# A change to a kernel

A Trainium2 kernel in raw Bass. Each change is traced through the code before it is run; then its result is given, and at the end why.

## The inputs

The reference program's inputs, by name, type and shape:

~~~text
L0_attn_x: float32 [4, 1024, 256]
L0_attn_W0: float32 [256, 256]
L0_attn_A_init: float32 [256, 8]
L0_attn_B_init: float32 [8, 256]
L0_attn_log_lr: float32 [256]
L0_attn_Wq: float32 [256, 256]
L0_attn_Wk: float32 [256, 256]
L0_attn_Wv: float32 [256, 256]
L0_attn_Wo: float32 [256, 256]
L0_attn_Wg: float32 [256, 256]
L0_attn_ln_g: float32 [256]
L0_attn_ln_b: float32 [256]
L0_attn_ls_g: float32 [256]
L0_ffn_gate_w: float32 [16, 256]
L0_ffn_Wg: float32 [16, 512, 256]
L0_ffn_Wu: float32 [16, 512, 256]
L0_ffn_Wd: float32 [16, 256, 512]
L0_ffn_Ws_g: float32 [512, 256]
L0_ffn_Ws_u: float32 [512, 256]
L0_ffn_Ws_d: float32 [256, 512]
L1_attn_gamma: float32 [256]
L1_attn_beta: float32 [256]
L1_attn_Wq: float32 [256, 1024]
L1_attn_Wkv: float32 [256, 2048]
L1_attn_Wo: float32 [1024, 256]
L1_ffn_Wr: float32 [8, 256]
L1_ffn_br: float32 [8]
L1_ffn_Wl1: float32 [8, 256, 1024]
L1_ffn_bl1: float32 [8, 1024]
L1_ffn_Wl2: float32 [8, 512, 256]
L1_ffn_bl2: float32 [8, 256]
L1_ffn_biases_N: float32 [8]
~~~

## The kernel

This version passes the check below. Parts that the changes do not touch are left out, as marked.

~~~python
from contextlib import ExitStack
import numpy as np
import concourse.bass as bass
from concourse import mybir
F32 = mybir.dt.float32
F32R = mybir.dt.float32r
I32 = mybir.dt.int32
U32 = mybir.dt.uint32
ALU = mybir.AluOpType
ACT = mybir.ActivationFunctionType
AX = mybir.AxisListType.X
ds = bass.ds
P = 128
B, T, C = 4, 1024, 256
N = B * T
NT = N // P
KC = C // P
CH = 512
NCH = N // CH
TC = CH // P
RANK = 8
EPS = 1e-5
ONE = 1
# ... lines 24 to 26 left out
HEADS, DH = 16, 64
INNER = HEADS * DH
PAIRS = HEADS // 2
TB = T // P
# ... lines 31 to 36 left out
class Steps:
    def __init__(self, eng, sem, per_turn=None):
        self.eng, self.sem, self.per_turn = eng, sem, per_turn
# ... lines 40 to 48 left out
    def wait(self):
        at = self.base + self.k
        self.eng.wait_ge(self.sem, (at if self.turn is None else self.turn * self.per_turn + at) + ONE)
class Scope:
# ... lines 53 to 55 left out
    def sb(self, name, cols, dt=F32, rows=P):
        return self.ctx.enter_context(self.nc.sbuf_tensor(f"{self.name}_{name}", [rows, cols], dt))
    def banks(self):
        ps = self.ctx.enter_context(self.nc.psum_tensor(f"{self.name}_ps", [P, 8 * CH], F32))
        self.all_banks = ps[:, :]
        return [ps[:, i * CH:(i + 1) * CH] for i in range(8)]
    def sem(self, name, software=False):
        assert not self.started
        self.from_one.append(not software)
        self.held.append(self.nc.alloc_semaphore(f"{self.name}_{name}"))
        return self.held[-1]
    def start(self):
        self.started = True
        engines = (self.nc.gpsimd, self.nc.vector, self.nc.scalar, self.nc.tensor, self.nc.sync)
        for i, sem in enumerate(x for x, one in zip(self.held, self.from_one) if one):
# ... lines 71 to 76 left out
    def sems(self, name, n=2, software=False):
        return [self.sem(f"{name}{i}", software) for i in range(n)]
# ... lines 79 to 82 left out
class Norm:
# ... lines 84 to 103 left out
    def invert(self, dve, st):
        dve.wait_ge(self.std_ready, 1 + ONE)
        st.done(dve.reciprocal(self.rstd[:, :], self.std[:, :]))
        st.wait()
        st.done(dve.tensor_tensor(out=self.t[:, :], in0=self.var[:, :], in1=self.rstd[:, :], op=ALU.mult))
        st.wait()
        st.done(dve.tensor_tensor(out=self.t[:, :], in0=self.t[:, :], in1=self.rstd[:, :], op=ALU.mult))
        st.wait()
        st.done(dve.tensor_scalar(self.t[:, :], self.t[:, :], -0.5, 1.5, ALU.mult, ALU.add))
        st.wait()
        st.done(dve.tensor_tensor(out=self.rstd[:, :], in0=self.rstd[:, :], in1=self.t[:, :], op=ALU.mult))
        st.wait()
def normalize(nc, name, d, first):
    with ExitStack() as ctx:
# ... lines 118 to 121 left out
        ident = s.sb("ident", P)
        gate_w = s.sb("gate_w", KC * n_exp)
        gain, off = s.sb("gain", KC), s.sb("off", KC)
        nx, nh = Norm(s, "nx"), Norm(s, "nh")
        logT = s.sb("logT", N, rows=n_exp)
        xT = d.xnT if first else None
        turned = [s.sb(f"turned{u}", KC * CH) for u in range(2)]
# ... lines 129 to 132 left out
        ps = s.banks()
        consts = s.sem("consts")
# ... lines 135 to 147 left out
        with nc.Block() as block:
            @block.sync
            def _(sp):
# ... lines 151 to 184 left out
            def _(dve):
# ... lines 186 to 213 left out
                with dve.Fori(0, H) as i:
                    st.loop(i, 2 * 2 * TC)
                    for u in range(2):
                        dve.wait_ge(turned_ps[u], KC * i + ONE)
                        dve.wait_ge(stored[u], 16 * i + ONE)
                        for t in range(TC):
                            at = i * (2 * TC) + (u * TC + t)
# ... lines 221 to 225 left out
                        for t in range(TC):
                            at = i * (2 * TC) + (u * TC + t)
# ... lines 228 to 238 left out
                with dve.Fori(0, H) as i:
                    st.loop(i, 2 * TC)
                    for u in range(2):
                        dve.wait_ge(turned_ps[u], KC * H + KC * i + ONE)
                        dve.wait_ge(stored[u], 16 * H + ONE)
                        for t in range(TC):
                            at = i * (2 * TC) + (u * TC + t)
# ... lines 246 to 251 left out
            def _(pe):
# ... lines 253 to 261 left out
                with pe.Fori(0, H) as i:
                    for u in range(2):
# ... lines 264 to 266 left out
                        for c in range(KC):
                            src = turned[u][:, c * CH:(c + 1) * CH]
# ... lines 269 to 275 left out
            def _(act):
# ... lines 277 to 295 left out
                with act.Fori(0, H) as i:
                    for u in range(2):
                        if not first:
                            act.wait_ge(stored[u], 16 * H + 16 * KC * i + ONE)
                        for c in range(KC):
                            act.wait_ge(turned_ps[u], KC * H + KC * i + c + 1 + ONE)
                            dst = d.hT[:, ds(i * (2 * CH) + c * N + u * CH, CH)] if first else turned[u][:, c * CH:(c + 1) * CH]
# ... lines 303 to 305 left out
def first_layer(nc, d):
    with ExitStack() as ctx:
        s = Scope(nc, "l0", ctx)
        wq, wk, wv, wg, w0 = (s.sb(x, KC * C) for x in ("wq", "wk", "wv", "wg", "w0"))
        wo = s.sb("wo", KC * C)
# ... lines 311 to 313 left out
        pos = s.sb("pos", T)
        ones = s.sb("ones", CH)
        sg, su, sd = s.sb("sg", KC * F0), s.sb("su", KC * F0), s.sb("sd", KF * C)
        ident = s.sb("ident", P)
        row0 = s.sb("row0", 1, rows=B * E0)
# ... lines 319 to 330 left out
        ps = s.banks()
        consts, router_in = s.sem("consts"), s.sem("router_in")
# ... lines 333 to 343 left out
        N_CONST = 15
        s.start()
        with nc.Block() as block:
            @block.sync
            def _(sp):
# ... lines 349 to 367 left out
            def _(pe):
                pe.wait_ge(router_in, 32 + ONE)
                for t in range(NT):
                    b, j = t // TB, t % TB
                    at = (j * B + b) * E0
# ... lines 373 to 445 left out
            def _(act):
# ... lines 447 to 479 left out
            def _(dve):
# ... lines 481 to 505 left out
                with dve.Fori(0, HB) as i:
                    st.loop(i, 2 * (2 * 3 + 4 * KC) + KC)
                    for u in range(2):
# ... lines 509 to 512 left out
                        def pick(r):
                            st.done(dve.max(best[:, :], work[:, :]))
                            st.wait()
                            at = i * 32 + (u * 2 + r) * 8
# ... lines 517 to 560 left out
                        for j in range(2):
                            dve.wait_ge(o_ps, 2 * g + j + 1 + ONE)
                            half = xr[u][:, j * 2 * C:(j + 1) * 2 * C]
# ... lines 564 to 574 left out
def experts(nc, d):
    with ExitStack() as ctx:
        s = Scope(nc, "ex", ctx)
        wg, wu, wd = ([s.sb(f"{n}{u}", w) for u in range(2)] for n, w in (("wg", KC * F0), ("wu", KC * F0), ("wd", KF * C)))
        ident = s.sb("ident", P)
# ... lines 580 to 585 left out
        ps = s.banks()
        consts, picked, go, added = s.sem("consts"), s.sem("picked"), s.sem("go"), s.sem("added")
        w_in, gathered, scattered = s.sems("w_in"), s.sems("gathered", software=True), s.sems("scattered", software=True)
        t_ps, xt_done, ffn_ps, gel_done, hid_done, dn_ps, eo_done = (s.sem(x) for x in ("t_ps", "xt_done", "ffn_ps", "gel_done", "hid_done", "dn_ps", "eo_done"))
        HE = E0 // 2
        s.start()
        with nc.Block() as block:
            @block.sync
            def _(sp):
                sp.dma_start(ident[:, :], d.ident).then_inc(consts, 16)
                def load(e, u):
                    sp.dma_start(wg[u][:, :], d.w["eg"][ds(e * P, P), :]).then_inc(w_in[u], 16)
                    sp.dma_start(wu[u][:, :], d.w["eu"][ds(e * P, P), :]).then_inc(w_in[u], 16)
                    sp.dma_start(wd[u][:, :], d.w["ed"][ds(e * P, P), :]).then_inc(w_in[u], 16)
# ... lines 600 to 607 left out
            def _(pool):
                by_expert = d.slot_row[:, :].rearrange("p (b e) -> p b e", b=B)
                def gather(i, u):
                    if not isinstance(i, int):
                        pool.wait_ge(scattered[u], 16 * B * i)
                    pool.tensor_copy(rows[u][:, :].unsqueeze(2), by_expert[:, :, ds(i * 2 + u, 1)]).then_inc(picked, 1)
                    pool.wait_ge(picked, i * 2 + u + 1 + ONE)
                    pool.wait_ge(t_ps, KC * 2 * i + ONE)
                    pool.sem_inc(go, 1)
                    for b in range(B):
                        pool.indirect_dma_start(out=xg[u][:, b * C:(b + 1) * C], out_offset=None, in_=d.xn["n0"],
                                                in_offset=bass.IndirectOffsetOnAxis(ap=rows[u][:, b:b + 1], axis=0)).then_inc(gathered[u], 16)
                def scatter(i, u):
# ... lines 621 to 623 left out
                    pool.sem_inc(added, 1)
# ... lines 625 to 640 left out
            def _(pe):
# ... lines 642 to 649 left out
                def expert(i, u, follow):
                    e = i * 2 + u
                    pe.wait_ge(xt_done, KC * (e + 1) + ONE)
                    pe.wait_ge(w_in[u], 48 * (i + 1) + ONE)
# ... lines 654 to 668 left out
                pe.wait_ge(consts, 16 + ONE)
# ... lines 670 to 676 left out
            def _(act):
                def turned(e, u):
                    for c in range(KC):
                        act.wait_ge(t_ps, KC * e + c + 1 + ONE)
                        act.activation(xT[u][c][:, :], ps[c], ACT.Copy).then_inc(xt_done, 1)
# ... lines 682 to 694 left out
            def _(dve):
                with dve.Fori(0, HE) as i:
                    for u in range(2):
                        e = i * 2 + u
                        for f in range(KF):
                            dve.wait_ge(gel_done, KF * e + f + 1 + ONE)
                            dve.tensor_tensor(out=hid[f][:, :], in0=gel[f % 2][:, :], in1=ps[3 + 2 * (f % 2)], op=ALU.mult).then_inc(hid_done, 1)
                        dve.wait_ge(added, e + ONE)
                        for b in range(B):
                            if b % 2 == 0:
                                dve.wait_ge(dn_ps, 2 * e + b // 2 + 1 + ONE)
                            dve.tensor_scalar(eo[u][:, b * C:(b + 1) * C], ps[6 + b // 2][:, (b % 2) * C:(b % 2 + 1) * C],
                                              d.slot_w[:, ds(b * E0 + e, 1)], None, ALU.mult).then_inc(eo_done, 1)
RING = 3
UNITS = 2 * TB
LAG = 4
# ... lines 711 to 759 stand in the diff
        s = Scope(nc, "at", ctx)
        h = s.sb("h", KC * T)
        w = [s.sb(f"w{u}", KC * QKV) for u in range(2)]
# ... lines 763 to 795 stand in the diff
        def run(eng, act_on, end=lambda b: None):
            act_on(FIRST_PLAN[0], -1, -1, 1)
            with eng.Fori(0, B - 1) as b:
                with eng.Fori(0, PAIRS // 2) as i:
                    for u in range(2):
                        act_on(BOTH[0], b * PAIRS + (i * 2 + u), i * 2 + u, u)
                end(b)
            it = (B - 1) * PAIRS
            with eng.Fori(0, PAIRS // 2 - 1) as i:
                for u in range(2):
                    act_on(BOTH[0], i * 2 + (it + u), i * 2 + u, u)
            act_on(BOTH[0], it + PAIRS - 2, PAIRS - 2, 0)
            act_on(LAST[0], it + PAIRS - 1, PAIRS - 1, 1)
            end(B - 1)
        def ring_uses(plan, it):
# ... lines 811 to 832 stand in the diff
                            sp.wait_ge(qkv_read, (b * PAIRS + (i * 2 + u + 1)) * TB + ONE)
                            sp.dma_start(w[u][:, :], d.w["qkv"][ds(i * (2 * P) + (2 + u) * P, P), :]).then_inc(w_in[u], 16)
# ... lines 835 to 848 stand in the diff
                sp.wait_ge(slots_zeroed, 16 * ZERO_PARTS + ONE)
# ... lines 850 to 919 stand in the diff
                                last = pe.matmul(ring[bank][:, t * C:(t + 1) * C], oT[:, (2 * n + t) * P:(2 * n + t + 1) * P],
                                                 wo[:, ds(pr * C, C)] if not isinstance(pr, int) else wo[:, pr * C:(pr + 1) * C],
                                                 start=True, stop=True)
                            last.then_inc(full[bank], 1)
# ... lines 924 to 969 stand in the diff
                            act.activation(oT[:, n * QW:(n + 1) * QW], ps[6][:, 0:QW], ACT.Copy).then_inc(o_done, 1)
                run(act, act_on)
            @block.gpsimd
# ... lines 973 to 997 stand in the diff
                    for x in range(RING):
                        if isinstance(b, int):
                            dve.wait_ge(read[x], (B * PAIRS - 1) * R_PAIR + R_FIRST + used(LAST[1], x) + ONE)
                        else:
                            dve.wait_ge(read[x], (b + 1) * (PAIRS * R_PAIR) + R_FIRST + ONE)
                    dve.wait_ge(slots_zeroed, 16 * ZERO_PARTS + ONE)
                    dve.wait_ge(y_out, b * 16 + ONE)
                    dve.tensor_copy(y_stage[:, :], y[:, :]).then_inc(y_staged, 1)
                    dve.wait_ge(y_staged, b + 1 + ONE)
                    dve.memset(y[:, :], 0.0).then_inc(y_zero, 1)
                    dve.wait_ge(y_zero, b + 2 + ONE)
# ... lines 1009 to 1036 stand in the diff
                                              in0=ring[bank][:, 0:4 * DH].rearrange("p (m e c) -> p m e c", m=2, e=2),
                                              in1=cos[:, n * 2 * DH:(n + 1) * 2 * DH].rearrange("p (m c) -> p m c", m=2).unsqueeze(2).to_broadcast([P, 2, 2, DH]),
                                              op=ALU.mult)
                            dve.tensor_tensor(out=t2[n % 2][:, :].rearrange("p (m h c) -> p m h c", m=4, h=2),
                                              in0=ring[bank][:, 0:4 * DH].rearrange("p (m h c) -> p m h c", m=4, h=2)[:, :, ::-1, :],
                                              in1=sin[:, n * 4 * DH:(n + 1) * 4 * DH].rearrange("p (m h c) -> p m h c", m=4, h=2),
                                              op=ALU.mult).then_inc(qkv_read, 1)
# ... lines 1044 to 1050 stand in the diff
                            dve.wait_ge(full[bank], r + use // RING + 1 + ONE)
                            part_y = y[:, n * 2 * C:(n + 1) * 2 * C]
                            dve.tensor_tensor(out=part_y, in0=part_y, in1=ring[bank], op=ALU.add).then_inc(read[bank], 1)
                dve.wait_ge(y_zero, 1 + ONE)
                run(dve, act_on, end)
def route(nc, d):
    with ExitStack() as ctx:
        s = Scope(nc, "rt", ctx)
        W = NT * E1
        ident, before, ones = s.sb("ident", P), s.sb("before", P), s.sb("ones", P)
        logT = s.sb("logT", N, rows=E1)
        br, bias, rank = s.sb("br", E1), s.sb("bias", E1), s.sb("rank", E1)
# ... lines 1063 to 1073 left out
        ps = s.banks()
        consts, log_in, xn_in = s.sem("consts"), s.sem("log_in"), s.sem("xn_in")
        tok_ps, less_max, expd, masks, counted, steps, slots_done = (s.sem(x) for x in (
            "tok_ps", "less_max", "expd", "masks", "counted", "steps", "slots_done"))
        sent = s.sem("sent", software=True)
# ... lines 1079 to 1085 left out
        with nc.Block() as block:
            @block.sync
            def _(sp):
                sp.dma_start(logT[:, :], d.logT["n1"]).then_inc(log_in, 16)
                for dst, src in ((ident, d.ident), (before, d.before), (br, d.w["br"]), (bias, d.w["bias"]), (rank, d.rank), (tile_no, d.tile_no)):
                    sp.dma_start(dst[:, :], src).then_inc(consts, 16)
                sp.dma_start(tiles(xn[:, :], NT), d.xn["n1"].rearrange("(t p) c -> p t c", p=P)).then_inc(xn_in, 16)
                for dst, src in ((d.moe_ident, d.ident), (d.moe_w1, d.w["w1"]), (d.moe_w2, d.w["w2"]), (d.moe_b1, d.w["bl1"]), (d.moe_b2, d.w["bl2"])):
                    sp.dma_start(dst[:, :], src).then_inc(d.moe_in, 16)
            @block.gpsimd
            def _(pool):
# ... lines 1097 to 1104 left out
            def _(pe):
                pe.wait_ge(log_in, 16 + ONE)
                pe.wait_ge(consts, 16 * 6 + ONE)
# ... lines 1108 to 1112 left out
                pe.matmul(ps[2][:, 0:W], ones[:, :], both[:, :], start=True, stop=True).then_inc(counted, 1)
            @block.scalar
            def _(act):
                act.wait_ge(less_max, 1 + ONE)
                act.activation(w[:, :], w[:, :], ACT.Exp).then_inc(expd, 1)
            @block.vector
            def _(dve):
# ... lines 1120 to 1124 left out
                dve.wait_ge(consts, 16 * 6 + ONE)
# ... lines 1126 to 1129 left out
                dve.tensor_tensor(out=te(w), in0=te(sc), in1=bcast(top[:, :], E1), op=ALU.subtract).then_inc(less_max, 1)
# ... lines 1131 to 1178 left out
def moe(nc, d):
    with ExitStack() as ctx:
        s = Scope(nc, "moe", ctx)
        w1, w2, b1, b2, ident, consts = d.moe_w1, d.moe_w2, d.moe_b1, d.moe_b2, d.moe_ident, d.moe_in
# ... lines 1183 to 1187 left out
        ps = s.banks()
        x_in, y_out = s.sems("x_in"), s.sems("y_out")
        xt_ps, xt_done, a_ps, b_ps, a_read, silu_done, b_read, hid_done, ht_ps, ht_done, y_ps, y_done = (s.sem(x) for x in (
# ... lines 1191 to 1203 left out
        with nc.Block() as block:
            @block.sync
            def _(sp):
# ... lines 1207 to 1223 left out
            def _(pe):
# ... lines 1225 to 1231 left out
                def step(j, u, first, last_one):
                    e = expert_of(pe, j)
                    e_before = None if first else expert_of(pe, j - 1)
                    def half(o, bank, signal):
# ... lines 1236 to 1269 left out
            def _(act):
# ... lines 1271 to 1288 left out
            def _(dve):
# ... lines 1290 to 1295 left out
                def step(j, u, first, last):
                    e = expert_of(dve, j)
                    dve.wait_ge(a_ps, j + 1 + ONE)
                    dve.tensor_tensor(out=gate[u][:, :], in0=ps[2 * u], in1=b1[:, ds(e * (2 * H1), H1)], op=ALU.add).then_inc(a_read, 1)
                    dve.wait_ge(b_ps, j + 1 + ONE)
                    dve.tensor_tensor(out=up[u][:, :], in0=ps[2 * u + 1], in1=b1[:, ds(e * (2 * H1) + H1, H1)], op=ALU.add).then_inc(b_read, 1)
# ... lines 1302 to 1309 left out
def combine(nc, d):
    with ExitStack() as ctx:
# ... lines 1312 to 1314 left out
        loaded, z_done, th_done, out_done, stored = (s.sems(x) for x in ("loaded", "z_done", "th_done", "out_done", "stored"))
        gathered = s.sems("gathered", software=True)
        steps = s.sem("steps")
        s.start()
        with nc.Block() as block:
            @block.gpsimd
            def _(pool):
                for g in range(NCH):
# ... lines 1323 to 1325 left out
                    for t in range(TC):
                        for k in range(TOP):
                            at = k * NT + g * TC + t
                            pool.indirect_dma_start(out=y[u][k][:, t * C:(t + 1) * C], out_offset=None, in_=d.yd,
                                                    in_offset=bass.IndirectOffsetOnAxis(ap=d.tok_slot[:, at:at + 1], axis=0)).then_inc(gathered[u], 16)
            @block.sync
            def _(sp):
# ... lines 1333 to 1343 left out
            def _(act):
# ... lines 1345 to 1349 left out
            def _(dve):
# ... lines 1351 to 1376 left out
def build(nc, d):
    def scratch(name, shape):
        return nc.dram_tensor(name, shape, F32, kind="Internal").ap()
# ... lines 1380 to 1382 left out
    d.hT1 = scratch("hT1_cols", [C, N])
# ... lines 1384 to 1395 left out
    with ExitStack() as kept:
# ... lines 1397 to 1399 left out
        with ExitStack() as weights:
# ... lines 1401 to 1403 left out
            d.moe_in = k.sem("loaded")
# ... lines 1405 to 1408 left out
def kernel(**inputs):
# ... lines 1410 to 1415 left out
        return np.concatenate([cols(m) for m in a], 1)
# ... lines 1417 to 1428 left out
        "br": every(f1["br"]), "bias": every(f1["biases_N"]),
    }
    three = (a1["Wq"], a1["Wkv"][:, :INNER], a1["Wkv"][:, INNER:])
    w["qkv"] = np.concatenate([cols(np.concatenate([m[:, p * 2 * DH:(p + 1) * 2 * DH] for m in three], 1)) for p in range(PAIRS)])
    freq = (1.0 / 10000.0 ** (np.arange(0, DH, 2, dtype=np.float32) / DH)).astype(np.float32)
    angle = (np.arange(T, dtype=np.float32)[:, None] * freq[None]).astype(np.float64)
    def rotary(lo, hi, heads):
        head = np.concatenate([lo, hi], 1)
        return each([np.concatenate([head * SCALE] * heads + [head] * heads, 1)[t * P:(t + 1) * P] for t in range(TB)]).astype(np.float32)
    tables = {
        "ident": np.eye(P, dtype=np.float32),
# ... lines 1440 to 1446 stand in the diff
    }
    nc = bacc.Bacc("TRN2", target_bir_lowering=False, num_devices=1)
    arrays = {}
    def given(name, a):
        arrays["in_" + name] = a = np.ascontiguousarray(a)
        return nc.dram_tensor("in_" + name, list(a.shape), mybir.dt.from_np(a.dtype), kind="ExternalInput").ap()
    d = Arrays()
    d.x = given("x", a0["x"].reshape(N, C))
    d.w = {n: given("w_" + n, a) for n, a in w.items()}
    d.gate_w = {"n0": given("gate_w", cols(f0["gate_w"].T)), "n1": given("Wr", cols(f1["Wr"].T))}
# ... lines 1457 to 1463 stand in the diff
    r = run_bass_kernel_spmd(nc, [arrays], core_ids=[0])
    return r.results[0]["out"].reshape(B, T, C)
~~~

## The check

Each version is built for the chip and then run in the instruction-level simulator with its race detector on. The run must end, and the outputs must be finite and agree with the reference within bounds. A version can fail by a data race, a semaphore race, a deadlock, NaN or inf, wrong values, a read of memory that it has not written, or a refusal by the build. The simulator fills memory that was never written with NaN and refuses most reads of bytes that still belong to an earlier tile.

## Change 1, to the kernel above

~~~diff
--- before.py
+++ after.py
@@ -711,49 +711,50 @@
 QW = 2 * P
 BF16 = mybir.dt.bfloat16
 def pair_plan(now, follow):
-    plan, x = [], 0
+    plan = []
     def add(*event):
         plan.append(event)
-    def turned_operands(count):
-        nonlocal x
-        for _ in range(count if follow else 0):
-            add("X", x)
-            x += 1
     if now:
-        for n in range(LAG, UNITS + LAG):
-            if follow and n - LAG < TB:
-                add("A", n - LAG)
-            add("T", n - LAG)
-            if n < UNITS:
-                add("S", n)
-            elif follow and n < UNITS + 2:
-                add("N", n - UNITS)
-            if (n - LAG) // 2 >= 4:
-                add("U", n - LAG)
-            more = 2 if 10 <= n < 16 else 0
-            turned_operands(more // 2)
-            if n % 4 == 0 and n > 4:
-                add("V", n // 4 - 2)
-            if n % 4 == 3 and n > 7:
-                add("W", n // 4 - 2)
-            turned_operands(more // 2)
-        if follow:
-            add("N", 2)
-        add("V", 3)
-        if follow:
-            add("N", 3)
-        add("W", 3)
+        for t in range(TB):
+            if t + 1 < TB:
+                add("R", t + 1)
+            elif follow:
+                add("Q", 0)
+            if follow:
+                add("A", t)
+            for j in range((t + 2) // 2):
+                add("T", (t, j))
+            if t + 2 < TB:
+                add("S", t + 2)
+            elif follow:
+                add("N", t + 2 - TB)
+            if t < 2:
+                add("Y", t)
+            if t in (4, 5) and follow:
+                add("X", t - 4)
+            if t + 2 < TB:
+                add("E", t + 2)
+            elif follow:
+                add("F", t + 2 - TB)
+            if t % 2 == 0 and t >= 2:
+                add("W", t // 2 - 1)
+            if t % 2 == 1:
+                add("V", t // 2)
+        add("W", TB // 2 - 1)
     else:
         for n in range(TB):
             add("A", n)
-        turned_operands(12)
-        for n in range(LAG):
-            add("N", n)
-    assert x == (12 if follow else 0)
-    out, ring = [], 0 if now else 1
+            if n in (4, 5):
+                add("X", n - 4)
+        add("N", 0)
+        add("F", 0)
+        add("N", 1)
+        add("F", 1)
+        add("Q", 0)
+    out, ring = [], 0 if now else 2
     for kind, n in plan:
         out.append((kind, n, ring))
-        ring += kind in "TUXWA"
+        ring += kind in "TXYWA"
     return out, ring
 def attention(nc, d):
     with ExitStack() as ctx:
@@ -763,33 +764,33 @@
         wo = s.sb("wo", PAIRS * C)
         cos, sin = s.sb("cos", TB * 2 * DH), s.sb("sin", TB * 4 * DH)
         ident = s.sb("ident", P)
-        ident_b, mask_b = s.sb("ident_b", P, BF16), s.sb("mask_b", P, BF16)
-        mask = s.sb("mask", P)
-        t1, t2, rot = ([s.sb(f"{n}{j}", 4 * DH) for j in range(2)] for n in ("t1", "t2", "rot"))
-        parts = s.sb("parts", TB * 12 * DH)
-        qT = [[s.sb(f"qT{u}{e}", T, F32R) for e in range(2)] for u in range(2)]
-        kT = [[[s.sb(f"kT{u}{e}{o}", T, F32R) for o in range(2)] for e in range(2)] for u in range(2)]
+        ident2, mask2 = s.sb("ident2", 2 * P), s.sb("mask2", 2 * P)
+        ident_b, mask_b = s.sb("ident_b", 2 * P, BF16), s.sb("mask_b", 2 * P, BF16)
+        t1, t2 = ([s.sb(f"{n}{j}", 4 * DH) for j in range(2)] for n in ("t1", "t2"))
+        rot = s.sb("rot", TB * 4 * DH)
+        qT, kT = ([s.sb(f"{n}{u}", T) for u in range(2)] for n in ("qT", "kT"))
         v = [s.sb(f"v{u}", TB * 2 * DH) for u in range(2)]
         p = [s.sb(f"p{j}", T) for j in range(LAG)]
-        pT = [[s.sb(f"pT{j}{e}", (j + 1) * 2 * QW) for e in range(2)] for j in range(4)]
+        pT = [s.sb(f"pT{j}", (j + 1) * 4 * QW) for j in range(4)]
         nmax, rsum = s.sb("nmax", UNITS), s.sb("rsum", UNITS)
         oT = s.sb("oT", T)
         y, y_stage = s.sb("y", TB * C), s.sb("y_stage", TB * C)
         ps = s.banks()
         ring = [ps[4], ps[5], ps[7]]
-        def scores(n):
-            at = n % 2 * 2 * CH
-            return s.all_banks[:, at:at + (n // 2 + 1) * P]
+        def scores(t, e):
+            return s.all_banks[:, e * 2 * CH:e * 2 * CH + (t + 1) * P]
         consts, bf_done = s.sem("consts"), s.sem("bf_done")
-        h_in, y_out = s.sem("h_in"), s.sem("y_out")
+        h_in, h_ready = s.sems("h_in"), s.sems("h_ready")
+        y_out = s.sem("y_out")
         w_in = s.sems("w_in")
-        qkv_read, rot_done, hi_done, lo_done = (s.sem(x) for x in ("qkv_read", "rot_done", "hi_done", "lo_done"))
+        qkv_read, rot_done = s.sem("qkv_read"), s.sem("rot_done")
         s_ps, max_done, exp_done, inv_done, norm_done = (s.sem(x) for x in ("s_ps", "max_done", "exp_done", "inv_done", "norm_done"))
         full, read = s.sems("full", RING), s.sems("read", RING)
         o_ps, o_done = s.sem("o_ps"), s.sem("o_done")
         y_staged, y_zero = s.sem("y_staged"), s.sem("y_zero")
         zeros_made, slots_zeroed = s.sem("zeros_made"), s.sem("slots_zeroed")
         ZERO_PARTS = SLOTS * C // (P * TB * C)
+        N_CONST = 6
         FIRST_PLAN, BOTH, LAST = pair_plan(False, True), pair_plan(True, True), pair_plan(True, False)
         R_FIRST, R_PAIR = FIRST_PLAN[1] // RING, BOTH[1] // RING
         assert BOTH[1] % RING == 0 and FIRST_PLAN[1] % RING == 0
@@ -811,22 +812,24 @@
             return 0 if plan is FIRST_PLAN[0] else it * R_PAIR + R_FIRST
         def used(turns, bank):
             return (turns + RING - 1 - bank) // RING
-        def part(t, m, o):
-            return parts[:, ((t * 4 + m) * 3 + o) * DH:((t * 4 + m) * 3 + o + 2) * DH]
-        def tile_parts(t):
-            return parts[:, t * 12 * DH:(t + 1) * 12 * DH].rearrange("p (m o c) -> p m o c", m=4, o=3)
+        def uses_to(plan, wanted):
+            return max(at for what, of, at in plan if wanted(what, of)) + 1
         s.start()
         with nc.Block() as block:
             @block.sync
             def _(sp):
-                for dst, src in ((ident, d.ident), (mask, d.mask), (wo, d.w["wo1"]), (cos, d.cos), (sin, d.sin)):
+                for dst, src in ((ident, d.ident), (ident2, d.ident2), (mask2, d.mask2), (wo, d.w["wo1"]), (cos, d.cos), (sin, d.sin)):
                     sp.dma_start(dst[:, :], src).then_inc(consts, 16)
-                def open_sequence(b):
+                sp.dma_start(w[0][:, :], d.w["qkv"][0:P, :]).then_inc(w_in[0], 16)
+                def load_h(b, half):
                     for c in range(KC):
-                        sp.dma_start(h[:, c * T:(c + 1) * T], d.hT1[c * P:(c + 1) * P, ds(b * T, T)]).then_inc(h_in, 16)
-                    sp.wait_ge(h_in, (b + 1) * (16 * KC) + ONE)
-                    for u in range(2):
-                        sp.dma_start(w[u][:, :], d.w["qkv"][u * P:(u + 1) * P, :]).then_inc(w_in[u], 16)
+                        sp.dma_start(h[:, c * T + half * CH:c * T + (half + 1) * CH],
+                                     d.hT1[c * P:(c + 1) * P, ds(b * T + half * CH, CH)]).then_inc(h_in[half], 16)
+                def h_loaded(b, half):
+                    sp.wait_ge(h_in[half], (b + 1) * (16 * KC) + ONE)
+                    sp.sem_inc(h_ready[half], PAIRS)
+                def first_weights(u):
+                    sp.dma_start(w[u][:, :], d.w["qkv"][u * P:(u + 1) * P, :]).then_inc(w_in[u], 16)
                 def other_weights(b):
                     with sp.Fori(0, PAIRS // 2 - 1) as i:
                         for u in range(2):
@@ -835,14 +838,25 @@
                 def store(b):
                     sp.wait_ge(y_staged, b + 1 + ONE)
                     sp.dma_start(d.y[ds(b * T, T), :].rearrange("(t p) c -> p t c", p=P), tiles(y_stage[:, :], TB)).then_inc(y_out, 16)
-                open_sequence(0)
+                load_h(0, 0)
+                load_h(0, 1)
+                first_weights(1)
+                h_loaded(0, 0)
+                h_loaded(0, 1)
                 sp.wait_ge(zeros_made, 1 + ONE)
                 for j in range(ZERO_PARTS):
                     sp.dma_start(d.xd[j * TB * P:(j + 1) * TB * P, :].rearrange("(p r) c -> p (r c)", p=P), y_stage[:, :]).then_inc(slots_zeroed, 16)
                 with sp.Fori(0, B - 1) as b:
                     other_weights(b)
+                    sp.wait_ge(qkv_read, (b + 1) * (PAIRS * TB) - TB + ONE)
+                    first_weights(0)
+                    sp.wait_ge(qkv_read, (b + 1) * (PAIRS * TB) - TB // 2 + ONE)
+                    load_h(b + 1, 0)
+                    h_loaded(b + 1, 0)
                     sp.wait_ge(qkv_read, (b + 1) * (PAIRS * TB) + ONE)
-                    open_sequence(b + 1)
+                    load_h(b + 1, 1)
+                    first_weights(1)
+                    h_loaded(b + 1, 1)
                     store(b)
                 other_weights(B - 1)
                 store(B - 1)
@@ -850,70 +864,79 @@
                 sp.wait_ge(y_out, 16 * B + ONE)
             @block.tensor
             def _(pe):
-                pe.wait_ge(consts, 16 * 5 + ONE)
+                pe.wait_ge(consts, 16 * N_CONST + ONE)
                 pe.wait_ge(bf_done, 2 + ONE)
-                pe.sem_inc(full[0], 1)
-                pe.sem_inc(read[0], 1)
+                for bank in range(2):
+                    pe.sem_inc(full[bank], 1)
+                    pe.sem_inc(read[bank], 1)
                 def act_on(plan, it, pr, u):
                     r, nx = ring_uses(plan, it), it + 1
-                    last_x = max([at for what, _, at in plan if what == "X"], default=0) + 1
                     for kind, n, use in plan:
+                        bank = use % RING
                         if kind == "A":
                             if n == 0:
                                 pe.wait_ge(w_in[1 - u], (it + u) * 8 + 16 + ONE)
-                            bank = use % RING
+                            if n % 4 == 0:
+                                pe.wait_ge(h_ready[n // 4], nx + 1 + ONE)
                             pe.wait_ge(read[bank], r + use // RING + ONE)
                             for k in range(KC):
                                 last = pe.matmul(ring[bank][:, 0:QKV], h[:, k * T + n * P:k * T + (n + 1) * P],
                                                  w[1 - u][:, k * QKV:(k + 1) * QKV], start=k == 0, stop=k == KC - 1)
                             last.then_inc(full[bank], 1)
-                        elif kind == "X":
-                            m, half = n % 6, n // 6
-                            pe.wait_ge(lo_done, nx * TB + 4 * (half + 1) + ONE)
-                            bank = use % RING
+                        elif kind in "XY":
+                            half = int(kind == "Y")
+                            of = nx if kind == "X" else it
+                            pe.wait_ge(rot_done, of * TB + 4 * (half + 1) + ONE)
                             pe.wait_ge(read[bank], r + use // RING + ONE)
                             for t in range(4):
-                                src = part(4 * half + t, m if m < 2 else 2 + (m - 2) // 2, int(m in (3, 5)))
-                                last = pe.transpose(ring[bank][:, t * P:(t + 1) * P], src, ident[:, :])
+                                at = (4 * half + t) * 4 * DH + n * P
+                                last = pe.transpose(ring[bank][:, t * P:(t + 1) * P], rot[:, at:at + P], ident[:, :])
                             last.then_inc(full[bank], 1)
                         elif kind in "SN":
-                            e, t = n % 2, n // 2
                             of, x = (it, u) if kind == "S" else (nx, 1 - u)
-                            if kind == "N" and n == 0:
-                                for bank in range(RING):
-                                    pe.wait_ge(read[bank], r + used(last_x, bank) + ONE)
-                            if plan is not FIRST_PLAN[0] or n >= 2:
-                                pe.wait_ge(exp_done, of * UNITS + (n - 1) + ONE)
-                            width = (t + 1) * P
+                            if (kind, n) in (("N", 0), ("S", 4)):
+                                operands = uses_to(plan, lambda what, m: what == ("X" if kind == "N" else "Y"))
+                                for b in range(RING):
+                                    pe.wait_ge(read[b], r + used(operands, b) + ONE)
+                            width = (n + 1) * P
+                            lo = n * P % CH
+                            if plan is not FIRST_PLAN[0] or n >= 1:
+                                pe.wait_ge(exp_done, of * UNITS + 2 * n + ONE)
                             for at in range(0, width, CH):
                                 to = min(at + CH, width)
-                                bank = ps[2 * e + at // CH]
-                                pe.matmul(bank[:, 0:to - at], qT[x][e][:, t * P:(t + 1) * P], kT[x][e][0][:, at:to], start=True, stop=False)
-                                if to == width:
-                                    pe.matmul(bank[:, to - at - P:to - at], ident_b[:, :], mask_b[:, :], start=False, stop=False,
-                                              skip_group_check=True)
-                                last = pe.matmul(bank[:, 0:to - at], qT[x][e][:, t * P:(t + 1) * P], kT[x][e][1][:, at:to], start=False, stop=True)
-                            last.then_inc(s_ps, 1)
-                        elif kind in "TU":
-                            pe.wait_ge(norm_done, it * UNITS + n + 1 + ONE)
-                            bank, k0 = use % RING, 4 * (kind == "U")
+                                for e in range(2):
+                                    pe.matmul(ps[2 * e + at // CH][:, 0:to - at], qT[x][e * DH:(e + 1) * DH, n * P:(n + 1) * P],
+                                              kT[x][e * DH:(e + 1) * DH, at:to], start=True, stop=True)
+                            for j in range(2):
+                                for e in range(2):
+                                    last = pe.matmul(ps[2 * e + n * P // CH][:, lo:lo + P], ident_b[e * DH:(e + 1) * DH, j * P:(j + 1) * P],
+                                                     mask_b[e * DH:(e + 1) * DH, j * P:(j + 1) * P], start=False, stop=j == 1,
+                                                     skip_group_check=True)
+                                    if j == 1:
+                                        last.then_inc(s_ps, 1)
+                        elif kind == "T":
+                            t, j = n
+                            if j == 0:
+                                pe.wait_ge(norm_done, it * UNITS + 2 * t + 2 + ONE)
                             pe.wait_ge(read[bank], r + use // RING + ONE)
-                            for k in range(k0, min(k0 + 4, n // 2 + 1)):
-                                last = pe.transpose(ring[bank][:, (k - k0) * P:(k - k0 + 1) * P], p[n % LAG][:, k * P:(k + 1) * P], ident[:, :])
+                            for i in range(4 * j, min(4 * j + 4, 2 * (t + 1))):
+                                k, e = i // 2, i % 2
+                                last = pe.transpose(ring[bank][:, (i - 4 * j) * P:(i - 4 * j + 1) * P],
+                                                    p[(2 * t + e) % LAG][:, k * P:(k + 1) * P], ident[:, :])
                             last.then_inc(full[bank], 1)
                         elif kind == "V":
-                            before = max(at for what, of, at in plan if what in "TU" and of <= 4 * n + 3) + 1
-                            for bank in range(RING):
-                                pe.wait_ge(read[bank], r + used(before, bank) + ONE)
+                            turned = uses_to(plan, lambda what, m: what == "T" and m[0] <= 2 * n + 1)
+                            for b in range(RING):
+                                pe.wait_ge(read[b], r + used(turned, b) + ONE)
                             pe.wait_ge(o_done, 4 * it + n + ONE)
                             for k in range(2 * (n + 1)):
                                 skip = max(0, k * P - n * QW)
                                 for e in range(2):
+                                    at = (k * 2 + e) * QW
                                     last = pe.matmul(ps[6][e * DH:(e + 1) * DH, skip:QW], v[u][:, (k * 2 + e) * DH:(k * 2 + e + 1) * DH],
-                                                     pT[n][e][:, k * QW + skip:(k + 1) * QW], start=k == 0, stop=k == 2 * (n + 1) - 1)
+                                                     pT[n][:, at + skip:at + QW], start=k == 0, stop=k == 2 * (n + 1) - 1)
                             last.then_inc(o_ps, 1)
                         elif kind == "W":
-                            bank = use % RING
                             pe.wait_ge(o_done, 4 * it + n + 1 + ONE)
                             pe.wait_ge(read[bank], r + use // RING + ONE)
                             for t in range(2):
@@ -924,46 +947,31 @@
                 run(pe, act_on)
             @block.scalar
             def _(act):
-                act.wait_ge(consts, 16 * 5 + ONE)
-                act.activation(ident_b[:, :], ident[:, :], ACT.Copy).then_inc(bf_done, 1)
-                act.activation(mask_b[:, :], mask[:, :], ACT.Copy).then_inc(bf_done, 1)
+                act.wait_ge(consts, 16 * N_CONST + ONE)
+                act.activation(ident_b[:, :], ident2[:, :], ACT.Copy).then_inc(bf_done, 1)
+                act.activation(mask_b[:, :], mask2[:, :], ACT.Copy).then_inc(bf_done, 1)
                 def act_on(plan, it, pr, u):
                     r = ring_uses(plan, it)
-                    def high(n):
-                        act.wait_ge(rot_done, (it + 1) * TB + n + 1 + ONE)
-                        x4 = rot[n % 2][:, :].rearrange("p (m c) -> p m c", m=4).unsqueeze(2).to_broadcast([P, 4, 2, DH])
-                        act.activation(tile_parts(n)[:, :, 0:3:2, :].bitcast(F32R), x4, ACT.Copy).then_inc(hi_done, 1)
-                    def exp(of, n):
-                        act.wait_ge(max_done, of * UNITS + n + 1 + ONE)
-                        act.activation(p[n % LAG][:, 0:(n // 2 + 1) * P], scores(n), ACT.Exp, bias=nmax[:, n:n + 1],
-                                       accum_out=rsum[:, n:n + 1]).then_inc(exp_done, 1)
                     for kind, n, use in plan:
-                        if kind in "SN":
-                            if n >= 1:
-                                exp(it if kind == "S" else it + 1, n - 1)
-                            elif plan is not FIRST_PLAN[0]:
-                                exp(it, UNITS - 1)
-                            if n == TB + LAG and plan is not LAST[0]:
-                                high(TB - 1)
-                        elif kind in "TU":
-                            if plan is LAST[0] and kind == "T" and n == UNITS - LAG:
-                                exp(it, UNITS - 1)
-                            quarter, q = n // 4, n // 2 % 2
-                            bank, k0 = use % RING, 4 * (kind == "U")
-                            k1 = min(k0 + 4, n // 2 + 1)
+                        bank = use % RING
+                        if kind in "EF":
+                            of = it if kind == "E" else it + 1
+                            for e in range(2):
+                                unit = 2 * n + e
+                                act.wait_ge(max_done, of * UNITS + unit + 1 + ONE)
+                                act.activation(p[unit % LAG][:, 0:(n + 1) * P], scores(n, e), ACT.Exp, bias=nmax[:, unit:unit + 1],
+                                               accum_out=rsum[:, unit:unit + 1]).then_inc(exp_done, 1)
+                        elif kind == "T":
+                            t, j = n
+                            i0, i1 = 4 * j, min(4 * j + 4, 2 * (t + 1))
                             act.wait_ge(full[bank], r + use // RING + 1 + ONE)
-                            dst = pT[quarter][n % 2][:, k0 * QW:k1 * QW].rearrange("p (k c) -> p k c", c=QW)[:, :, q * P:(q + 1) * P]
-                            act.activation(dst, ring[bank][:, 0:(k1 - k0) * P].rearrange("p (k c) -> p k c", c=P), ACT.Copy).then_inc(read[bank], 1)
-                        elif kind == "A":
-                            if n >= 1:
-                                high(n - 1)
-                            if n == TB - 1 and plan is FIRST_PLAN[0]:
-                                high(n)
-                        elif kind == "X":
-                            m, half = n % 6, n // 6
-                            bank = use % RING
+                            dst = pT[t // 2][:, i0 * QW:i1 * QW].rearrange("p (k c) -> p k c", c=QW)[:, :, t % 2 * P:(t % 2 + 1) * P]
+                            act.activation(dst, ring[bank][:, 0:(i1 - i0) * P].rearrange("p (k c) -> p k c", c=P), ACT.Copy).then_inc(read[bank], 1)
+                        elif kind in "XY":
+                            half = int(kind == "Y")
+                            x = u if kind == "Y" else 1 - u
                             act.wait_ge(full[bank], r + use // RING + 1 + ONE)
-                            dst = qT[1 - u][m] if m < 2 else kT[1 - u][(m - 2) // 2][m % 2]
+                            dst = (qT, kT)[n][x]
                             act.activation(dst[:, half * CH:(half + 1) * CH], ring[bank], ACT.Copy).then_inc(read[bank], 1)
                         elif kind == "V":
                             act.wait_ge(o_ps, 4 * it + n + 1 + ONE)
@@ -973,25 +981,14 @@
             def _(pool):
                 def act_on(plan, it, pr, u):
                     nx = it + 1
-                    def rotate(n):
-                        pool.wait_ge(lo_done, nx * TB + max(n - 1, 0) + ONE)
-                        pool.wait_ge(qkv_read, nx * TB + n + 1 + ONE)
-                        pool.tensor_tensor(out=rot[n % 2][:, :], in0=t1[n % 2][:, :], in1=t2[n % 2][:, :], op=ALU.add).then_inc(rot_done, 1)
-                    def low(n):
-                        pool.wait_ge(hi_done, nx * TB + n + 1 + ONE)
-                        x4 = rot[n % 2][:, :].rearrange("p (m c) -> p m c", m=4)
-                        p4 = tile_parts(n)
-                        pool.tensor_tensor(out=p4[:, :, 1, :], in0=x4, in1=p4[:, :, 0, :], op=ALU.subtract).then_inc(lo_done, 1)
-                    if plan is not LAST[0]:
-                        for n in range(TB + 1):
-                            if n < TB:
-                                rotate(n)
-                            if n >= 1:
-                                low(n - 1)
+                    for kind, n, use in plan:
+                        if kind == "A":
+                            pool.wait_ge(qkv_read, nx * TB + n + 1 + ONE)
+                            pool.tensor_tensor(out=rot[:, n * 4 * DH:(n + 1) * 4 * DH], in0=t1[n % 2][:, :], in1=t2[n % 2][:, :], op=ALU.add).then_inc(rot_done, 1)
                 run(pool, act_on)
             @block.vector
             def _(dve):
-                dve.wait_ge(consts, 16 * 5 + ONE)
+                dve.wait_ge(consts, 16 * N_CONST + ONE)
                 dve.memset(y_stage[:, :], 0.0).then_inc(zeros_made, 1)
                 dve.memset(y[:, :], 0.0).then_inc(y_zero, 1)
                 def end(b):
@@ -1009,28 +1006,26 @@
                 def act_on(plan, it, pr, u):
                     r, nx = ring_uses(plan, it), it + 1
                     alone = plan is FIRST_PLAN[0]
-                    def invert(of, n):
-                        dve.wait_ge(exp_done, of * UNITS + n + 1 + ONE)
-                        dve.reciprocal(rsum[:, n:n + 1], rsum[:, n:n + 1]).then_inc(inv_done, 1)
-                        dve.wait_ge(inv_done, of * UNITS + n + 1 + ONE)
-                        buf = p[n % LAG][:, 0:(n // 2 + 1) * P]
-                        dve.tensor_scalar(buf, buf, rsum[:, n:n + 1], None, ALU.mult).then_inc(norm_done, 1)
                     for kind, n, use in plan:
+                        bank = use % RING
                         if kind in "SN":
                             of = it if kind == "S" else nx
-                            dve.wait_ge(s_ps, of * UNITS + n + 1 + ONE)
-                            dve.tensor_reduce(out=nmax[:, n:n + 1], in_=scores(n), axis=AX, op=ALU.max, negate=True).then_inc(max_done, 1)
-                            if n >= 2:
-                                invert(of, n - 2)
-                            elif not alone:
-                                invert(it, UNITS - 2 + n)
-                            if n == UNITS - 1 and plan is LAST[0]:
-                                invert(of, n - 1)
-                                invert(of, n)
+                            for e in range(2):
+                                unit = 2 * n + e
+                                dve.wait_ge(s_ps, of * UNITS + unit + 1 + ONE)
+                                dve.tensor_reduce(out=nmax[:, unit:unit + 1], in_=scores(n, e), axis=AX, op=ALU.max, negate=True).then_inc(max_done, 1)
+                        elif kind in "RQ":
+                            of = it if kind == "R" else nx
+                            dve.wait_ge(exp_done, of * UNITS + 2 * n + 2 + ONE)
+                            dve.reciprocal(rsum[:, 2 * n:2 * n + 2], rsum[:, 2 * n:2 * n + 2]).then_inc(inv_done, 1)
+                            dve.wait_ge(inv_done, of * TB + n + 1 + ONE)
+                            for e in range(2):
+                                unit = 2 * n + e
+                                buf = p[unit % LAG][:, 0:(n + 1) * P]
+                                dve.tensor_scalar(buf, buf, rsum[:, unit:unit + 1], None, ALU.mult).then_inc(norm_done, 1)
                         elif kind == "A":
                             if not alone or n >= 2:
                                 dve.wait_ge(rot_done, nx * TB + (n - 1) + ONE)
-                            bank = use % RING
                             dve.wait_ge(full[bank], r + use // RING + 1 + ONE)
                             dve.tensor_copy(v[1 - u][:, n * 2 * DH:(n + 1) * 2 * DH], ring[bank][:, 4 * DH:6 * DH])
                             dve.tensor_tensor(out=t1[n % 2][:, :].rearrange("p (m e c) -> p m e c", m=2, e=2),
@@ -1044,7 +1039,6 @@
                             dve.wait_ge(qkv_read, nx * TB + n + 1 + ONE)
                             dve.nop().then_inc(read[bank], 1)
                         elif kind == "W":
-                            bank = use % RING
                             if n == 0:
                                 for x in range(RING):
                                     dve.wait_ge(read[x], r + ONE)
@@ -1440,7 +1434,8 @@
         "pos": every((1.0 / (1.0 + 0.1 * np.log(np.arange(1, T + 1, dtype=np.float64)))).astype(np.float32)),
         "row0": (np.arange(B * E0) // E0 * T).astype(np.float32)[:, None],
         "cos": rotary(np.cos(angle), np.cos(angle), 1), "sin": rotary(-np.sin(angle), np.sin(angle), 2),
-        "mask": np.triu(np.full((P, P), -3e38, np.float32), 1),
+        "ident2": np.tile(np.eye(P, dtype=np.float32).reshape(2, DH, P).transpose(1, 0, 2).reshape(DH, 2 * P), (2, 1)),
+        "mask2": np.tile(np.triu(np.full((P, P), -3e38, np.float32), 1).reshape(2, DH, P).transpose(1, 0, 2).reshape(DH, 2 * P), (2, 1)),
         "before": np.triu(np.ones((P, P), np.float32), 1),
         "rank": every(np.arange(E1, 0, -1, dtype=np.float32)),
         "tile_no": every(np.arange(SLOT_TILES, dtype=np.float32)),
@@ -1457,7 +1452,8 @@
     d.gain = {"n0": given("ln_g", cols(a0["ln_g"][:, None])), "n1": given("gamma", cols(a1["gamma"][:, None]))}
     d.off = {"n0": given("ln_b", cols(a0["ln_b"][:, None])), "n1": given("beta", cols(a1["beta"][:, None]))}
     t = {n: given(n, a) for n, a in tables.items()}
-    d.ident, d.pos, d.row0, d.cos, d.sin, d.mask = t["ident"], t["pos"], t["row0"], t["cos"], t["sin"], t["mask"]
+    d.ident, d.pos, d.row0, d.cos, d.sin = t["ident"], t["pos"], t["row0"], t["cos"], t["sin"]
+    d.ident2, d.mask2 = t["ident2"], t["mask2"]
     d.before, d.rank, d.tile_no = t["before"], t["rank"], t["tile_no"]
     d.out = nc.dram_tensor("out", [N, C], F32, kind="ExternalOutput").ap()
     build(nc, d)
~~~

### Trace

1. The hunks in order.
- `pair_plan`: rebuilt per tile t, with events R/Q (normalize), A, T as (t, j), S/N, Y/X, E/F (exp), W, V. The ring offset of the first plan becomes 2.
- Buffers: F32R `qT`/`kT` pieces and `parts` go. `qT`, `kT` become two F32 buffers each, `rot` holds all TB tiles, `pT[j]` is merged over heads, and `ident2`, `mask2` are new.
- Semaphores: `h_in` and the new `h_ready` are pairs; `hi_done`, `lo_done` go. `N_CONST` is 6.
- SP: `h` loads in halves; weights load earlier.
- PE: K=64 scores, two-part mask matmuls, paired T.
- ACT, Pool and DVE follow the new plan.
- Host: tables `ident2`, `mask2`; `mask` goes.

2. Ring arithmetic. BOTH has T counts (t+2)//2 = 1,1,2,2,3,3,4,4, which is 20, plus A 8, X 2, Y 2, W 4, giving 36, so R_PAIR = 12. FIRST has A 8 and X 2 from offset 2, giving 12, so R_FIRST = 4. Both asserts hold. The two padded uses are covered by `pe.sem_inc(full[bank], 1)` and `read` for banks 0 and 1. Use 2 waits `read[2]` at 0; use 3 waits `read[0]` at 1, which the pad gives. Each use waits for the previous read of its bank, so increments of `read` by ACT and DVE cannot overtake each other.

3. Score operands. Transpose n of a tile takes `rot[:, at:at + P]` with `at = (4*half+t)*4*DH + n*P`: n=0 is both q heads, n=1 both k heads. After it, head e sits on partitions e*64 to e*64+63 in both operands, so start partitions agree at 0 or 64. Do two row tiles write one bank? Head 0 writes `ps[0]`, `ps[1]` and head 1 writes `ps[2]`, `ps[3]`, for scores and mask alike. The Trainium skill's page "PSUM — Partial Sum Buffer" forbids different row tiles in one bank; they are kept apart.

4. Mask. Row r of `ident2` in block j is eye row j*64+r, repeated on the upper 64 partitions; `mask2` likewise. Summing over j gives identity.T @ mask on the diagonal block. For n=5, lo = 640 % 512 = 128 in bank 2e+1, whose chunk started at column 512. The fp32 matmul with `start=True` set the bits there, so `start=False` adds. -3e38 stays finite in bf16. The group is stopped before the mask matmuls, but these carry `skip_group_check=True` and the last has `stop=j == 1`. `s_ps` rises once per head, on that head's last matmul; head 0 can then be read while head 1 is written in other banks.

5. Score bank reuse. S n waits `exp_done` at of*16+2n, so both exps of tile n-1 are finished; an exp follows its max. ACT reads head 0 only after its `max_done`, while DVE reads head 1 in banks 2 and 3. No shared bank.

6. Are q/k halves ready? X (half 0 of the next pair) runs at t=4,5 after `rot_done` nx*8+4; N 0 at t=6 waits `read` up to the X uses. Y (half 1) runs at t=0,1 after `rot_done` it*8+8; S 4 at t=2 waits up to the Y uses. S 2 and S 3 touch columns below 512 only, so they need half 0 alone. FIRST has X before N 0; LAST has Y and no N, so neither `max` is empty.

7. `rot` lives across a pair boundary: Y reads tiles 4 to 7 at t=0,1 while Pool writes the next pair's tiles. Does Pool overwrite tile 4 too early? Pool's tile 4 waits `qkv_read` for A 4, DVE waited `full` for A 4, and A 4 follows Y on PE. "TensorE: Matmul & The Clock Gate" says matmuls complete in program order, so Y has finished reading. Tile 0 is likewise behind X. `t1`/`t2` are guarded by `rot_done` at nx*8+n-1: for n=0 it covers the previous tile 6, the last user of slot 0.

8. `p` has four buffers; tile t+2 reuses those of t. ACT does all T evacuations of t, each after `full`, before E t+2; F 0 follows T 6 and F 1 follows T 7. Normalization of t precedes T t by `norm_done` it*16+2t+2. `inv_done`: Q in FIRST gives 1, R 1..7 at it=0 give 2..8, Q for pair 1 gives 9, matching of*8+n+1. DVE waits it before the multiply reads `rsum`.

9. `pT[j]` has 4(j+1) blocks of QW; k up to 2j+1 and e give exactly 4(j+1). For k=2n+1 the left half is never written, and `skip` = 128 avoids it. V waits `read` for all T uses up to tile 2n+1, so every block read is written. Its overwrite by the next pair comes after V in PE order and behind `full`.

10. Deadlock. At t: DVE R t+1 needs E t+1, which ACT ran at t-1; DVE then does A t and the max of t+2. PE does A t, T t, S t+2 needing exp t+1. ACT E t+2 needs that max. W at even t needs V's `o_done` from t-1. At t=7, Q 0 needs F 0 from t=6, N 1 needs F 0, F 1 needs N 1's max. At the next t=0, R 1 needs F 1. FIRST ends N0 F0 N1 F1 Q0, with N 0 skipping the exp wait. No cycle.

11. `h` halves. `h_ready[half]` rises 8 per sequence; the wait is nx+1, between 8b+1 and 8b+8, so the pair crossing into sequence b+1 waits for the new data. Half 0 is reloaded after `qkv_read` 64(b+1)-4, when A 0..3 of the last pair are consumed; half 1 after 64(b+1). Each `h_in[half]` wait is the total of all DMAs issued on it, so no partial count satisfies it.

12. Weights. `w[0]` is reloaded after 64(b+1)-8, when pair 6, its last user, is done; `w[1]` after pair 7. PE's waits: it=-1 gives 16, it=0 gives 16, it=1 gives 32, one DMA per use. SP then waits `y_staged`; DVE reaches `end(b)` after it=8b+7, which needs only `w[0]` and the new `h`, already loaded. No circular wait.

13. Constants and space. Six DMAs give 96, which matches `N_CONST`; the printed uses of `d.mask` are all replaced. Space shrinks: `parts` alone frees 24 KiB against 6 KiB more for `rot`. Pool's add stays in SBUF.

14. Forecast: no fault found. The riskiest new access is Pool writing `rot` tiles 4 to 7 after Y's transposes; `pool.wait_ge(qkv_read, nx * TB + n + 1 + ONE)` closes it through DVE's `full` wait. What remains is the treatment of the mask matmuls after a stopped group, which `skip_group_check` addresses. A pass is expected.

Verdict before the run: it passes the check (chance of passing: 83 in 100).

### Result

The version passed the check. It also gave the right result on a Trainium2 chip.

## Why change 1 passed

A near version failed with a data race:

~~~text
RaceCondition: Single-core race (core 0)
WRITE(at_ident) without proper synchronization with prior op WRITE(at_ident) that updates at_consts to 17, but this WRITE only waited on at_consts >= 0 since its last clear or decrement (262 increments before that are not counted). Both are SDMA packets (numbered per (queue, engine) ring, over the whole run, in the order their producers registered them): prior is packets on HWDGE queue of SP (qSPDynamicHW) engines 0,1,2,3,4,5,6,7,8,9,10,11,12,13,14,15 (#165 on engine 0); current is packets on HWDGE queue of SP (qSPDynamicHW) engines 0,1,2,3,4,5,6,7,8,9,10,11,12,13,14,15 (#176 on engine 0): sam [cut]
[cut]
~~~

From that version to this one:

~~~diff
--- before.py
+++ after.py
@@ -791,5 +791,5 @@
         zeros_made, slots_zeroed = s.sem("zeros_made"), s.sem("slots_zeroed")
         ZERO_PARTS = SLOTS * C // (P * TB * C)
-        N_CONST = 7
+        N_CONST = 6
         FIRST_PLAN, BOTH, LAST = pair_plan(False, True), pair_plan(True, True), pair_plan(True, False)
         R_FIRST, R_PAIR = FIRST_PLAN[1] // RING, BOTH[1] // RING
@@ -841,5 +841,4 @@
                 load_h(0, 0)
                 load_h(0, 1)
-                sp.dma_start(ident[:, :], d.ident).then_inc(consts, 16)
                 first_weights(1)
                 h_loaded(0, 0)
@@ -901,12 +900,12 @@
                                     pe.wait_ge(read[b], r + used(operands, b) + ONE)
                             width = (n + 1) * P
+                            lo = n * P % CH
+                            if plan is not FIRST_PLAN[0] or n >= 1:
+                                pe.wait_ge(exp_done, of * UNITS + 2 * n + ONE)
                             for at in range(0, width, CH):
                                 to = min(at + CH, width)
                                 for e in range(2):
-                                    if at == 0 and (plan is not FIRST_PLAN[0] or n >= 1):
-                                        pe.wait_ge(exp_done, of * UNITS + (2 * n - 1 + e) + ONE)
                                     pe.matmul(ps[2 * e + at // CH][:, 0:to - at], qT[x][e * DH:(e + 1) * DH, n * P:(n + 1) * P],
-                                              kT[x][e * DH:(e + 1) * DH, at:to], start=True, stop=to < width)
-                            lo = n * P % CH
+                                              kT[x][e * DH:(e + 1) * DH, at:to], start=True, stop=True)
                             for j in range(2):
                                 for e in range(2):
~~~

The passing version issues one load of `ident`. It is the first entry of the tuple `((ident, d.ident), (ident2, d.ident2), (mask2, d.mask2), (wo, d.w["wo1"]), (cos, d.cos), (sin, d.sin))`. That makes six DMAs with `.then_inc(consts, 16)`, so 6 × 16 = 96 matches `N_CONST = 6`, and the engines wait for all six before using any constant.

The near version also issued `sp.dma_start(ident[:, :], d.ident).then_inc(consts, 16)` after `load_h(0, 1)`, with `N_CONST = 7`. The message names WRITE(at_ident) twice. The first brings `consts` to 17, which is the base of 1 plus 16. The packet numbers fit one per DMA: after #165 come five constants, `w[0]` and four `h` pieces, ten in all, so the repeated load is #176.

SP waits on nothing between the two. A consumer's wait for all seven orders the reads, not one write against the other. The message shows it for two writes, and the skill page "DMA: Bandwidth & Descriptors" agrees: one engine and queue do not order two DMAs that write the same bytes, and here SP's wait on the first one's completion semaphore before the second would order them.

Both loads copy the same source, so harm to values on a chip is unlikely (not run).

The trace in hindsight. The pass rests on steps 2 to 13 together. For the near version's fault the relevant one is step 13: "Six DMAs give 96, which matches `N_CONST`". That count is right, but the step did not ask whether two DMAs write one constant, which is what the near version got wrong.

Step 14 left open the treatment of the mask matmuls after a stopped group. This build, the simulator run and the chip run accepted the code as written.

To carry over. When a change adds or moves constant loads, check that each destination is loaded once, besides matching the count of DMAs to the wait. A later wait for all of them does not order two writes to one buffer.
